# A change to a kernel

A Trainium2 kernel in Tile for eight cores. Each change is traced through the code before it is run; then its result is given, and at the end why.

## The inputs

From the reference program:

~~~python
kernel_name = 'mk_vit_tower_d1_tok_img256_4c2545'
~~~

The reference program's inputs, by name, type and shape, before any split over the cores:

~~~text
x: bfloat16 [16, 3, 512, 512]
L0_tok_W: bfloat16 [256, 768]
L0_tok_b: bfloat16 [256]
L0_attn_w_qkv: bfloat16 [256, 768]
L0_attn_w_out: bfloat16 [256, 256]
L0_attn_b_out: bfloat16 [256]
L0_attn_kan_a: bfloat16 [256]
L0_attn_kan_b: bfloat16 [256]
L0_ffn_sW1: bfloat16 [256, 256]
L0_ffn_sb1: bfloat16 [256]
L0_ffn_sW2: bfloat16 [256, 128]
L0_ffn_sb2: bfloat16 [128]
L0_ffn_sW3: bfloat16 [128, 256]
L0_ffn_sb3: bfloat16 [256]
L0_ffn_eW1: bfloat16 [4, 256, 128]
L0_ffn_eb1: bfloat16 [4, 128]
L0_ffn_eW2: bfloat16 [4, 128, 64]
L0_ffn_eb2: bfloat16 [4, 64]
L0_ffn_eW3: bfloat16 [4, 64, 256]
L0_ffn_eb3: bfloat16 [4, 256]
L0_ffn_gW: bfloat16 [256, 4]
L0_ffn_gb: bfloat16 [4]
~~~

## The kernel

This version passes the check below. Parts that the changes do not touch are left out, as marked.

~~~python
import itertools
from collections import deque
import numpy as np
import ml_dtypes
import concourse.tile as tile
from concourse import bass, mybir
from concourse.kernels.custom_comms.mesh import tile_mesh_allgather_device
F32 = mybir.dt.float32
BF16 = mybir.dt.bfloat16
F16 = mybir.dt.float16
I16 = mybir.dt.int16
I32 = mybir.dt.int32
ACTF = mybir.ActivationFunctionType
ALU = mybir.AluOpType
AX = mybir.AxisListType
PSUM = bass.MemoryType.PSUM
NTOK = 1024
CW = 512
CSC = 65536.0 / (4.0 * np.pi)
WSC = 16.0
MR = 1.5 * 2.0**23 * 2048.0
SINSC = float(2.0 * np.pi / 65536.0 * (1.0 - 1e-6))
PSC = 32.0 ** -0.5
EPS = 1e-5
def input_shard_spec():
    return {"x": (("core_a", "core_b", "hbm"), None, None, None)}
def _consts():
# ... lines 28 to 44 left out
    for p in range(128):
        for s in range(2):
            rr[p, s, 16 * s + p // 8] = 1.0
    mask = np.zeros((128, 4, 8), np.float32)
    for p in range(128):
        mask[p, p // 32, :] = 1.0
    rep = np.zeros((16, 2, 128), np.float32)
    for i in range(16):
        for t in range(2):
            for g in range(4):
                rep[i, t, g * 32 + t * 16 + i] = 1.0
    ident = np.eye(128, dtype=np.float32)
    sel = np.zeros((5, 2, 128), np.float32)
    for e in range(4):
        sel[e, e // 2, (e % 2) * 64:(e % 2) * 64 + 64] = 1.0
    mag = np.zeros((128, 3, 128), np.float32)
    mag[0] = 3072.0
    for p in range(128):
        if (p // 32) % 2 == 0:
            mag[0, 1, p] = 3076.0
        if p >= 64:
            mag[0, 2, p] = 3074.0
    isl = np.zeros((128, 1), np.float32)
    for p in range(128):
        isl[p] = 1.0 if 32 <= p < 64 else 0.0
    tri = np.tile((np.arange(4)[None, :] < np.arange(4)[:, None]).astype(np.float32).reshape(1, 16), (128, 4))
    mask = np.concatenate([mask.reshape(128, 32), isl, tri], axis=1)
    blk = np.zeros((128, 128), np.float32)
    for p in range(128):
        blk[p, 32 * (p // 32):32 * (p // 32) + 32] = 1.0
    h = np.float16
    bf = ml_dtypes.bfloat16
    return dict(ident=ident.astype(bf), mag=mag.reshape(128, 384).astype(h),
                ru=ru.reshape(128, 1024).astype(h), rv=rv.reshape(128, 256).astype(h), rr=rr.reshape(128, 64).astype(bf),
                mask=mask.astype(np.float32), rep=rep.reshape(16, 256).astype(bf),
                sel=sel.reshape(5, 256).astype(bf), blk=blk.astype(bf))
class K:
    def __init__(self, tc, ins, out, dev):
        self.tc, self.nc, self.ins, self.out, self.dev = tc, tc.nc, ins, out, dev
        self.lag = deque()
    def pa(self):
        return self.psa.tile([128, 1024], F32, name="pa")
    def pd(self):
        return self.psd.tile([128, 512], F32, name="pd")
    def mm(self, out, lhsT, rhs, start, stop):
        for ct in range(lhsT.shape[-1] // 32):
            c = slice(32 * ct, 32 * ct + 32)
            self.nc.tensor.matmul(out[c], lhsT=lhsT[:, c], rhs=rhs, start=start, stop=stop,
                                  tile_position=(0, 32 * ct), skip_group_check=True)
    def pump(self, n=1):
        for _ in range(n):
            if self.lag:
                self.lag.popleft()()
    def setup(self):
        nc, ins, C = self.nc, self.ins, self.const
        cs = _consts()
        shapes = dict(ident=BF16, mag=F16, ru=F16, rv=F16, rr=BF16, mask=F32, rep=BF16, sel=BF16, blk=BF16)
        self.t = t = {n: C.tile(list(cs[n].shape), d, name="c_" + n) for n, d in shapes.items()}
        def table(n, eng):
            eng.dma_start(out=t[n][:], in_=nc.inline_tensor(cs[n], name="tab_" + n)[:, :])
        wn, wq = [v[:].rearrange("p a b -> p (a b)")[:, 0:1536].rearrange("p (t k) -> p t k", t=2) for v in self.vt]
        tokb = C.tile([128, 2], BF16, name="tokb")
        ab = C.tile([16, 2, 8, 2], BF16, name="ab")
        self.ones256 = C.tile([128, 128], BF16, name="ones256")
        nc.vector.memset(self.ones256[:], 1.0 / 256.0)
        warm = self.kT[0][:, 0, 0:512]
        nc.vector.memset(warm, 0.0)
        nc.sync.dma_start(out=wn, in_=ins["L0_tok_W"][:, :].rearrange("(t p) k -> p t k", p=128))
        table("ident", nc.scalar)
        self.load_x(0, 0, [nc.sync, nc.scalar])
        self.exp_table()
        with nc.allow_non_contiguous_dma("small bias vectors"):
            nc.gpsimd.dma_start(out=tokb[:], in_=ins["L0_tok_b"][:].rearrange("(t p) -> p t", p=128))
        self.load_x(0, 1, [nc.sync])
        nc.sync.dma_start(out=wq, in_=ins["L0_attn_w_qkv"][:, :].rearrange("(t p) k -> p t k", p=128))
        for q in range(2):
            nc.gpsimd.memset(self.ys[q][64:96, :, CW:], -8192.0)
        table("mag", nc.gpsimd)
        for n, k in enumerate(("L0_attn_kan_a", "L0_attn_kan_b")):
            nc.gpsimd.dma_start(out=ab[:, n, :, :].rearrange("p q r -> p (q r)"),
                                in_=ins[k][:].rearrange("(i w) -> i w", i=16))
        for n in ("rep", "mask", "rv", "ru", "rr"):
            table(n, nc.gpsimd)
        self.id3 = t["ident"][:].rearrange("p (t f) -> p t f", t=1)
        pw = self.pd()
        for _ in range(9):
            nc.tensor.matmul(pw[:], lhsT=self.ones256[:], rhs=warm, start=True, stop=True)
        self.wt = C.tile([96, 8, 2, 128], BF16, name="wt")
        idn = self.id3[:, 0, 0:128]
        wn2 = self.kT[1][:].rearrange("p a b -> p (a b)")[:, 0:1536].rearrange("p (t x i r) -> p t x i r", t=2, x=8, i=2)
        for et, cp in ((0, nc.vector.tensor_copy), (1, nc.scalar.copy)):
            cp(wn2[:, et, :, :, :], wn[:, et, :].rearrange("p (r x i) -> p x i r", x=8, i=2))
        for q in range(2):
            ps = self.pd()
            pb = ps[0:96, :].bitcast(BF16).rearrange("p (x t f) -> p x t f", x=4, t=2)
            for x in range(4):
                for et in range(2):
                    src = wn2[:, et, 4 * q + x, :, :].rearrange("p i r -> p (i r)")
                    nc.tensor.transpose(pb[:, x, et, :], src, idn)
            nc.vector.tensor_copy(self.wt[:, 4 * q:4 * q + 2, :, :], pb[:, 0:2, :, :])
            nc.scalar.copy(self.wt[:, 4 * q + 2:4 * q + 4, :, :], pb[:, 2:4, :, :])
        for _ in range(8):
            nc.tensor.matmul(pw[:], lhsT=self.ones256[:], rhs=warm, start=True, stop=True)
        self.tokb = C.tile([128, 2], F32, name="f_tokb")
        nc.vector.tensor_copy(self.tokb[:], tokb[:])
        self.epst = C.tile([128, 1], F32, name="epst")
        nc.vector.memset(self.epst[:], EPS)
        self.lncs = C.tile([128, 1], F32, name="lncs")
        nc.vector.memset(self.lncs[:], float(np.log(CSC / WSC)))
        self.row4096 = C.tile([128, 512], F16, name="row4096")
        nc.vector.memset(self.row4096[:], 4096.0)
        o = self.ones128 = C.tile([128, 128], BF16, name="ones128")
        nc.vector.memset(o[:], 1.0)
        self.ones32, self.onesr, self.onesr16 = o[:, 0:32], o[0:1, :], o[0:16, :]
        self.wq = C.tile([128, 2, 256], F16, name="wq")
        self.wkd = C.tile([128, 2, 4, 2, 2, 32], F16, name="wkd")
        self.wk = C.tile([128, 2, 256], F16, name="wk")
        self.wv = C.tile([128, 2, 256], F16, name="wv")
        self.wks = C.tile([128, 2, 2, 4, 3, 4, 8], F16, name="wks")
        nc.vector.memset(self.wks[:], 0.0)
        self.wq_in = wq
        self.ab = ab
    def scale_k(self):
        nc, wq = self.nc, self.wq_in
        for et in range(2):
            for tt in range(2):
                src = wq[:, et, 256 + 128 * tt:256 + 128 * tt + 128].rearrange("p (j s r) -> p j s r", j=4, s=4)
                for x in range(2):
                    nc.vector.tensor_scalar_mul(self.wks[:, et, tt, :, x, :, :].rearrange("p s j r -> p j s r"), src, WSC)
        for et in range(2):
            for m in range(2):
                nc.vector.tensor_scalar_mul(
                    self.wkd[:, et, :, :, m, :].rearrange("p h j d -> p (h j) d"),
                    wq[:, et, 256:512].rearrange("p (h d) -> p h d", d=32), WSC)
    def scale_rest(self):
        nc, wq = self.nc, self.wq_in
        for et in range(2):
            for tt in range(2):
                src = wq[:, et, 256 + 128 * tt:256 + 128 * tt + 128].rearrange("p (j s r) -> p j s r", j=4, s=4)
                nc.gpsimd.tensor_scalar_mul(
                    self.wk[:, et, 128 * tt:128 * tt + 128].rearrange("p (s j r) -> p j s r", s=4, j=4), src, -WSC)
            nc.gpsimd.tensor_scalar_mul(self.wv[:, et, :], wq[:, et, 512:768], WSC)
            nc.gpsimd.tensor_scalar_mul(self.wq[:, et, :], wq[:, et, 0:256], WSC)
    def setup2(self):
        nc, ins, C = self.nc, self.ins, self.const
        todo = []
        def vec(name, pat, shape):
            b = C.tile(shape, BF16, name="b_" + name)
            nc.gpsimd.dma_start(out=b[:], in_=pat)
            f = C.tile(shape, F32, name="f_" + name)
            todo.append((f, b))
            return f
        def wload(name, pat, shape):
            b = C.tile(shape, BF16, name="w_" + name)
            nc.gpsimd.dma_start(out=b[:], in_=pat)
            return b
        nc.gpsimd.dma_start(out=self.t["blk"][:], in_=nc.inline_tensor(_consts()["blk"], name="tab_blk")[:, :])
        nc.gpsimd.dma_start(out=self.t["sel"][:], in_=nc.inline_tensor(_consts()["sel"], name="tab_sel")[:, :])
        self.wo = wload("wo", ins["L0_attn_w_out"][:, :].rearrange("(t p) k -> p t k", p=128), [128, 2, 256])
        with nc.allow_non_contiguous_dma("small bias vectors"):
            self.bout = vec("bout", ins["L0_attn_b_out"][:].rearrange("(t p) -> p t", p=128), [128, 2])
            self.sb1 = vec("sb1", ins["L0_ffn_sb1"][:].rearrange("(t p) -> p t", p=128), [128, 2])
# ... lines 207 to 212 left out
        self.ew1 = C.tile([128, 4, 2, 128], BF16, name="ew1")
        self.ew2 = C.tile([128, 4, 64], BF16, name="ew2")
        self.ew3 = C.tile([128, 2, 256], BF16, name="ew3")
        for e in range(4):
            nc.gpsimd.dma_start(out=self.ew1[:, e, :, :], in_=ins["L0_ffn_eW1"][e, :, :].rearrange("(t p) k -> p t k", p=128))
            nc.gpsimd.dma_start(out=self.ew2[:, e, :], in_=ins["L0_ffn_eW2"][e, :, :])
            nc.gpsimd.dma_start(out=self.ew3[64 * (e % 2):64 * (e % 2) + 64, e // 2, :], in_=ins["L0_ffn_eW3"][e, :, :])
        self.gw = wload("gw", ins["L0_ffn_gW"][:, :].rearrange("(t p) k -> p t k", p=128), [128, 2, 4])
        self.gb = wload("gb", ins["L0_ffn_gb"][:].rearrange("(o k) -> o k", o=1), [1, 4])
        self.b3 = C.tile([5, 256], BF16, name="b3")
        nc.gpsimd.dma_start(out=self.b3[0:4, :], in_=ins["L0_ffn_eb3"][:, :])
        nc.gpsimd.dma_start(out=self.b3[4:5, :], in_=ins["L0_ffn_sb3"][:].rearrange("(o k) -> o k", o=1))
        for f, b in todo:
            nc.gpsimd.tensor_copy(f[:], b[:])
    def kan_weights(self):
        nc, ab, C, W = self.nc, self.ab, self.const, self.const
        if True:
            aa = W.tile([16, 2, 16], F32, name="aa")
            abf = ab[:].rearrange("p n q r -> p (n q r)")
            nc.vector.scalar_tensor_tensor(aa[:].rearrange("p n w -> p (n w)"), abf, -1.0, abf, ALU.mult, ALU.max)
            mn = W.tile([16, 16], F32, name="mn")
            nc.vector.tensor_tensor(mn[:], aa[:, 0, :], aa[:, 1, :], ALU.min)
            nc.vector.tensor_tensor(aa[:, 0, :], aa[:, 0, :], aa[:, 1, :], ALU.max)
            nc.vector.scalar_tensor_tensor(mn[:], mn[:], 0.41422, aa[:, 0, :], ALU.mult, ALU.add)
            nc.vector.tensor_reduce(aa[:, 1, 0:1], mn[:], AX.X, ALU.add)
            kb = W.tile([16, 1], BF16, name="kb")
            nc.vector.tensor_scalar_mul(kb[:], aa[:, 1, 0:1], 1.03 * PSC)
            fr = W.tile([16, 2, 2, 8], F32, name="fr")
            nc.vector.tensor_tensor(fr[:, 0, :, :], ab[:, :, :, 1], ab[:, :, :, 0], ALU.add)
            nc.vector.tensor_tensor(fr[:, 1, :, :], ab[:, :, :, 1], ab[:, :, :, 0], ALU.subtract)
            fq = W.tile([16, 2, 2, 2, 4], F32, name="fq")
            for b in range(4):
                hi, lo = fr[:, :, :, 4 + b], fr[:, :, :, 3 - b]
                nc.vector.tensor_tensor(fq[:, :, 0, :, b], hi, lo, ALU.add)
                nc.vector.tensor_tensor(fq[:, :, 1, :, b], hi, lo, ALU.subtract)
            gc = W.tile([16, 2, 2, 2, 4], BF16, name="gc")
            for tA in range(2):
# ... lines 250 to 257 left out
            self.kb = C.tile([128, 1], F32, name="kbound")
# ... lines 259 to 264 left out
            self.wT = C.tile([128, 2, 32], BF16, name="wT")
# ... lines 266 to 269 left out
    def load_x(self, b, c, engs):
        xt = self.big.tile([128, 16, 512], BF16, name="big")
        x = self.ins["x"]
        n = 0
        for ch in range(3):
            src = x[b, ch, 256 * c:256 * c + 256, :].rearrange("(n y) w -> y n w", y=16)
            for r, w in ((16 * ch, 0), (48 + 16 * ch, 1)):
                engs[n % len(engs)].dma_start(out=xt[r:r + 16, :, 0:512 - w], in_=src[:, :, w:])
                n += 1
        self.xt[b, c] = xt
    def embed(self, b, c, hb=None):
        nc = self.nc
        xt = self.xt[b, c]
        sl = slice(CW * c, CW * c + CW)
        for et in range(2):
            ps = self.pd()
            for i in range(8):
                self.mm(ps[:].rearrange("p (n w) -> p n w", n=16), self.wt[:, i, et, :],
                        xt[0:96, :, :].rearrange("p n (w x) -> p n w x", x=16)[:, :, :, 2 * i], i == 0, i == 7)
                yield
            if hb is not None:
                nc.scalar.activation(hb[:, et, :], ps[:], ACTF.Identity, bias=self.tokb[:, et:et + 1])
            if hb is not None and c == 1:
                nc.scalar.activation(self.h[b][:, et, sl], ps[:], ACTF.Identity, bias=self.tokb[:, et:et + 1])
            else:
                nc.vector.tensor_scalar_add(self.h[b][:, et, sl], ps[:], self.tokb[:, et:et + 1])
        yield
    def ln(self, h, hb, n, bias, fast, have=False):
        nc, wk = self.nc, self.work
        if not have:
            if fast:
                nc.scalar.copy(hb, h)
                yield
            else:
                nc.gpsimd.tensor_copy(hb, h)
                yield
                yield
            yield
        pm = self.pd()
        for et in range(2):
            self.mm(pm[:, 0:n], self.ones256[:], hb[:, et, :], et == 0, et == 1)
        hc = wk.tile([128, 2, CW], F32, name="hc")
        sq = wk.tile([128, 2, CW], BF16, name="sq")
        for et in range(2):
            nc.vector.tensor_tensor(hc[:, et, 0:n], h[:, et, :], pm[:, 0:n], ALU.subtract)
            if fast:
                nc.scalar.activation(sq[:, et, 0:n], hc[:, et, 0:n], ACTF.Square)
            else:
                nc.vector.tensor_tensor(sq[:, et, 0:n], hc[:, et, 0:n], hc[:, et, 0:n], ALU.mult)
        for _ in range(4):
            yield
        pv = self.pd()
        for et in range(2):
            self.mm(pv[:, 0:n], self.ones256[:], sq[:, et, 0:n], et == 0, et == 1)
        yield
        lv = wk.tile([128, CW], F32, name="lv")
        nc.scalar.activation(lv[:, 0:n], pv[:, 0:n], ACTF.Ln, bias=self.epst[:])
        rs = lv
        if bias is None:
            nc.scalar.activation(rs[:, 0:n], lv[:, 0:n], ACTF.Exp, scale=-0.5)
        else:
            nc.scalar.activation(rs[:, 0:n], lv[:, 0:n], ACTF.Exp, scale=-0.5, bias=bias[:])
        yield
        self.lnout = hc, rs
    def ln1(self, b, c, fast, hb=None):
        nc, wk = self.nc, self.work
        sl = slice(CW * c, CW * c + CW)
        have = hb is not None
        if not have:
            hb = wk.tile([128, 2, CW], BF16, name="hb", bufs=2)
        yield from self.ln(self.h[b][:, :, sl], hb[:], CW, self.lncs, fast, have)
        hc, rs = self.lnout
        xn = wk.tile([128, 2, CW], F16, name="xn", bufs=2)
        for et in range(2):
            nc.vector.tensor_tensor(xn[:, et, :], hc[:, et, :], rs[:], ALU.mult)
        self.xn[b, c] = xn
        yield
    def kproj_direct(self, b, c):
        nc, wk = self.nc, self.work
        sl = slice(CW * c, CW * c + CW)
        xn = self.xn[b, c]
        ck = self.t["mag"][:, 256:352]
        for t in range(2):
            for s in range(4):
                ps = self.pd()
                for et in range(2):
                    self.mm(ps[0:96, :], self.wks[:, et, t, s, :, :, :].rearrange("p x j r -> p (x j r)"), xn[:, et, :], et == 0, False)
                    yield
                self.mm(ps[0:96, :], ck, self.row4096[:], False, True)
                y = ps[0:96, :].bitcast(I16).rearrange("p (n s) -> p n s", s=2)[:, :, 0]
                hi = wk.tile([128, CW], F16, name="hi", bufs=2)
                nc.vector.tensor_scalar(hi[0:96, :], y, MR, MR, ALU.add, ALU.subtract)
                nc.vector.scalar_tensor_tensor(self.ys[t][0:96, s, sl], y, self.isl[0:96, 0:1], hi[0:96, :], ALU.mult, ALU.subtract)
                yield
    def kproj(self, b, c, fast):
        nc, wk = self.nc, self.work
        sl = slice(CW * c, CW * c + CW)
        xn = self.xn[b, c]
        engs = [nc.sync, nc.gpsimd] if fast else [nc.sync]
        n = 0
        for t in range(2):
            ps = self.pd()
            for et in range(2):
                self.mm(ps[:], self.wk[:, et, 128 * t:128 * t + 128], xn[:, et, :], et == 0, False)
                yield
            self.mm(ps[:], self.t["mag"][:, 0:128], self.row4096[:], False, True)
            y = ps[:].bitcast(I16).rearrange("p (n s) -> p n s", s=2)[:, :, 0]
            hi = wk.tile([128, CW], F16, name="hi", bufs=2)
            lo = wk.tile([128, CW], F16, name="lo", bufs=2)
            nc.vector.tensor_scalar(hi[:], y, MR, MR, ALU.add, ALU.subtract)
            nc.vector.tensor_tensor(lo[:], hi[:], y, ALU.subtract)
            ys = self.ys[t]
            for s in range(4):
                for x, q in ((0, hi), (1, lo)):
                    engs[n % len(engs)].dma_start(out=ys[32 * x:32 * x + 32, s, sl], in_=q[32 * s:32 * s + 32, :])
                    n += 1
            yield
    def qv(self, b, c, fast):
        nc = self.nc
        sl = slice(CW * c, CW * c + CW)
        xn = self.xn[b, c]
        for t in range(2):
            ps = self.pd()
            for et in range(2):
                self.mm(ps[:], self.wq[:, et, 128 * t:128 * t + 128], xn[:, et, :], et == 0, et == 1)
                yield
            qc = self.work.tile([128, CW], BF16, name="qc", bufs=4)
            nc.vector.tensor_scalar_mul(qc[:], ps[:], 1.0 / CSC)
            qa = self.work.tile([128, CW], BF16, name="qa")
            nc.vector.tensor_scalar(qa[:].bitcast(I16), qc[:].bitcast(I16), 0x7FFF, None, ALU.bitwise_and)
            for j in range(4):
                for m in range(2):
                    r = 64 * (j % 2) + 32 * m
                    nc.sync.dma_start(out=self.qz[b][r:r + 32, 4 * t + j, sl], in_=qc[32 * j:32 * j + 32, :])
            yield
            ps = self.pd()
            self.mm(ps[:], self.t["blk"][:], qa[:], True, True)
            nc.vector.tensor_reduce(self.fl[b][:, 2 * c + t:2 * c + t + 1], ps[:], AX.X, ALU.max)
            yield
        for p2 in range(2):
            ps = self.pd()
            for i in range(2):
                kt = 2 * p2 + i
                for et in range(2):
                    self.mm(ps[:, 256 * i:256 * i + 256], xn[:, et, 128 * kt:128 * kt + 128], self.wv[:, et, :], i == 0 and et == 0, et == 1)
                yield
            nc.vector.tensor_scalar_mul(self.vt[b][:, 4 * c + 2 * p2:4 * c + 2 * p2 + 2, :], ps[:].rearrange("p (i f) -> p i f", i=2), 1.0 / CSC)
            yield
    def mc(self, b, c):
        nc = self.nc
        sl = slice(CW * c, CW * c + CW)
        xn = self.xn[b, c]
        for hp2 in range(2):
            pc = self.pa()
            for i in range(2):
                hp = 2 * hp2 + i
                o = pc[:, CW * i:CW * i + CW]
                for et in range(2):
                    self.mm(o, self.wkd[:, et, hp, :, :, :].rearrange("p j m d -> p (j m d)"), xn[:, et, :], et == 0, False)
                self.mm(o, self.t["mag"][:, 128:256], self.row4096[:], False, True)
            y = pc[:].bitcast(I16).rearrange("p (h n s) -> p h n s", h=2, s=2)[:, :, :, 0]
            nc.scalar.activation(self.kT[b][:, 2 * hp2:2 * hp2 + 2, sl], y, ACTF.Sin, scale=SINSC)
            self.pump()
            yield
    def sin_tile(self, pp, name, bufs):
        o = self.uvp.tile([128, 2, CW], BF16, name=name, bufs=bufs)
        y = pp[:].bitcast(I16).rearrange("p (h n s) -> p h n s", h=2, s=2)[:, :, :, 0]
        self.nc.scalar.activation(o[:], y, ACTF.Sin, scale=SINSC)
        return o
    def kan(self, b):
        nc = self.nc
        ru = self.t["ru"][:].rearrange("p (j k f) -> p j k f", j=4, k=2)
        rv = self.t["rv"][:].rearrange("p (j f) -> p j f", j=4)
        rr = self.t["rr"][:].rearrange("p (s f) -> p s f", s=2)
        def T(P, st, g, jj, m):
            v, u = st["v"], st["u"]
            Tt = self.pd()
            for sp in range(2):
                for k in range(2):
                    q = 64 * sp + 32 * k
                    nc.tensor.matmul(Tt[q:q + 32, :], lhsT=self.wT[:, m, :], rhs=u[sp, k][:, jj, :],
                                     start=True, stop=True, tile_position=(0, q))
            z = self.zp.tile([128, CW], BF16, name="z")
            nc.vector.tensor_tensor(z[:], Tt[:], v[:, jj, :], ALU.mult)
            st["z", jj, m] = z
        def R(blk, st, g, hp, sl):
            if g == 0:
                blk["P"] = self.pd()
            P = blk["P"]
            for jj in range(2):
                for m in range(2):
                    q = 32 * (2 * jj + m)
                    nc.tensor.matmul(P[q:q + 32, :], lhsT=rr[:, g, :], rhs=st["z", jj, m][:],
                                     start=(g == 0), stop=(g == 1), tile_position=(0, q), skip_group_check=True)
            if g == 1:
                nc.vector.tensor_tensor(self.kT[b][:, hp, sl], P[:], self.kT[b][:, hp, sl], ALU.mult)
        for c in range(2):
            sl = slice(CW * c, CW * c + CW)
            for hp in range(4):
                t, j0 = hp // 2, 2 * (hp % 2)
                ys = self.ys[t]
                blk = {}
                for g in range(2):
                    st = {"u": {}}
                    for x in range(5):
                        pp = self.pa()
                        sp, k = divmod(max(x - 1, 0), 2)
                        for jj in range(2):
                            for ct in range(4):
                                if x == 0:
                                    w, y = rv[0:96, j0 + jj, 32 * (ct % 2):32 * (ct % 2) + 32], ys[0:96, 2 * g + ct // 2, sl]
                                else:
                                    w, y = ru[0:96, j0 + jj, k, 32 * ct:32 * ct + 32], ys[0:96, 2 * g + sp, sl]
                                nc.tensor.matmul(pp[32 * ct:32 * ct + 32, CW * jj:CW * jj + CW], lhsT=w, rhs=y,
                                                 start=True, stop=True, tile_position=(0, 32 * ct))
                        if x == 0:
                            st["v"] = self.sin_tile(pp, "vb", 2)
                        else:
                            st["u"][sp, k] = self.sin_tile(pp, "ub", 8)
                        self.pump()
                        yield
                    for jj in range(2):
                        for m in range(2):
                            self.lag.append(lambda st=st, g=g, jj=jj, m=m: T(None, st, g, jj, m))
                    self.lag.append(lambda blk=blk, st=st, g=g, hp=hp, sl=sl: R(blk, st, g, hp, sl))
    def attn(self, b):
        nc = self.nc
        def AV(blk, p, kt, t):
# ... lines 498 to 501 left out
            for hl in range(2):
                for jj in range(2):
                    j = 2 * hl + jj
                    h = 4 * t + j
                    nc.tensor.matmul(av[32 * j:32 * j + 32, 0:256], lhsT=self.vt[b][:, kt, 32 * h:32 * h + 32], rhs=v4(p)[:, jj, hl, :],
                                     start=(kt == 0), stop=(kt == 7), tile_position=(0, 32 * j), skip_group_check=True)
            for hl in range(2):
                for jj in range(2):
# ... lines 510 to 512 left out
            if kt == 7:
                rc = self.work.tile([128, 256], F32, name="rc")
# ... lines 515 to 519 left out
        for qc in range(4):
            qs = slice(256 * qc, 256 * qc + 256)
            for t in range(2):
                blk = {"qs": qs, "n": 2 * qc + t}
                for kt in range(8):
                    ks = slice(128 * kt, 128 * kt + 128)
                    S = self.pa()
# ... lines 527 to 533 left out
                    p = self.uvp.tile([128, 2, CW], BF16, name="ub", bufs=8)
# ... lines 535 to 537 left out
                    yield
    def ffn(self, b, off, N, fast=False):
        yield from self.ffn_a(b, off, N, fast)
        yield from self.ffn_b(b, off, N, fast)
    def ffn_a(self, b, off, N, fast=False):
        nc, wk = self.nc, self.work
        nt = N // 128
        sl = slice(off, off + N)
        h2 = wk.tile([128, 2, CW], F32, name="h2")
        hb2 = wk.tile([128, 2, CW], BF16, name="hb", bufs=2)
        for et in range(2):
# ... lines 549 to 556 left out
        xn = wk.tile([128, 2, CW], BF16, name="xn2", bufs=2)
        for et in range(2):
# ... lines 559 to 569 left out
        V = nc.vector
        def small(name, shape, d=F32):
            return wk.tile(shape, d, name=name)
        def bc(a):
            return a[:].rearrange("p (n o) -> p n o", o=1).to_broadcast([128, nt, 4])
# ... lines 575 to 588 left out
        other = pr[:].rearrange("p n (o e) -> p n o e", o=1).to_broadcast([128, nt, 4, 4])
# ... lines 590 to 606 left out
        wt = wk.tile([128, nt, 5], BF16, name="wtt", bufs=2)
# ... lines 608 to 611 left out
    def ffn_b(self, b, off, N, fast=False):
        nc, wk, V = self.nc, self.work, self.nc.vector
        nt = N // 128
        hb2, xn, wt = self.fs[b, off]
        def evac(o, ps, bias, act):
            if act:
                nc.scalar.activation(o, ps, ACTF.Relu, bias=bias)
            else:
                V.tensor_scalar(o, ps, bias, 0.0, ALU.add, ALU.max)
        s1 = wk.tile([128, 2, CW], BF16, name="s1")
# ... lines 622 to 628 left out
        for e in range(4):
# ... lines 630 to 632 left out
            e1 = wk.tile([128, CW], BF16, name="e1", bufs=4)
# ... lines 634 to 640 left out
        wT = wk.tile([5, CW], BF16, name="wTt")
        V.tensor_copy(wT[:, 0:N].rearrange("e (p n) -> e n p", n=nt), ptb[0:5, 0:N].rearrange("e (n p) -> e n p", n=nt))
        yield
        s2 = wk.tile([128, CW], BF16, name="s2")
# ... lines 645 to 649 left out
        g2 = wk.tile([128, 2, CW], BF16, name="g2")
        e2s = []
        for r in range(2):
# ... lines 653 to 658 left out
            e2 = wk.tile([128, CW], BF16, name="e2", bufs=2)
# ... lines 660 to 689 left out
    def exp_table(self):
        self.nc.scalar.preload_act_table_set("natural_log_exp_and_others")
    def drive(self, main, fillers, flush=False):
        todo = [[a, z, st, g, 0] for a, z, st, g in fillers]
        n = 0
        for _ in main:
            n += 1
            for f in list(todo):
                a, z, st, g, _n = f
                if n < a:
                    continue
                want = st * (n - a + 1) / (z - a + 1) if n < z else 1e9
                while f[4] < want:
                    f[4] += 1
                    try:
                        next(g)
                    except StopIteration:
                        todo.remove(f)
                        break
        if flush:
            self.flush()
        for f in todo:
            for _ in f[3]:
                pass
    def flag(self, b):
        nc, wk, C = self.nc, self.work, self.const
        mx = wk.tile([128, 1], F32, name="flm")
        nc.vector.tensor_reduce(mx[:], self.fl[b][:, 0:4], AX.X, ALU.max)
        nc.vector.tensor_scalar(mx[:], mx[:], self.kb[:, 0:1], None, ALU.mult)
        bad = wk.tile([128, 1], BF16, name="flb")
        nc.vector.tensor_scalar(bad[:], mx[:], 64.0, None, ALU.is_le)
        yield
        ps = self.pd()
        self.mm(ps[:, 0:1], self.ones128[:], bad[:], True, True)
        u = C.tile([128, 1], F32, name=f"unsafe{b}")
        nc.vector.tensor_scalar(u[:], ps[:, 0:1], 127.5, None, ALU.is_lt)
        cz = wk.tile([128, 1], F32, name="flz")
        nc.vector.tensor_scalar(cz[:], ps[:, 0:1], 127.5, 2.0**-64, ALU.is_ge, ALU.max)
        ic = C.tile([128, 1], F32, name=f"unscale{b}")
        nc.vector.tensor_scalar(ic[:], u[:], PSC * 2.0**64, PSC, ALU.mult, ALU.max)
        big = wk.tile([128, 1], F32, name="flg")
        nc.vector.tensor_scalar(big[:], u[:], 2.0**96, 1.0, ALU.mult, ALU.max)
        nc.vector.tensor_scalar(self.ones32c[b][:], self.ones32[:], big[:, 0:1], None, ALU.mult)
        for k in range(4):
            q = self.qz[b][:, 2 * k:2 * k + 2, :]
            nc.vector.tensor_scalar(q, q, cz[:, 0:1], None, ALU.mult)
        self.uns[b], self.unscale[b] = u, ic
        yield
    def guard(self):
        nc = self.nc
        cnt = self.const.tile([1, 1], I32, name="cnt_unsafe")
        nc.vector.tensor_tensor(cnt[:], self.uns[0][0:1, :], self.uns[1][0:1, :], ALU.add)
        rv = nc.values_load(cnt[0:1, 0:1], min_val=0, max_val=2)
        with self.tc.If(rv > 0):
            self.attn_max(0)
            for _ in self.ffn(0, 0, 512):
                pass
            self.attn_max(1)
    def attn_max(self, b):
        nc, wk = self.nc, self.work
        for h in range(8):
            for qt in range(8):
                qs = slice(128 * qt, 128 * qt + 128)
                S = self.pa()
                for k in range(2):
                    nc.tensor.matmul(S[:, 512 * k:512 * k + 512], lhsT=self.qz[b][:, h, qs], rhs=self.kT[b][:, h // 2, 512 * k:512 * k + 512], start=True, stop=True)
                mx = wk.tile([128, 1], F32, name="fmx")
                nc.vector.tensor_reduce(mx[:], S[:], AX.X, ALU.max)
                nc.vector.tensor_scalar(mx[:], mx[:], self.unscale[b][:, 0:1], -1.0, ALU.mult, ALU.mult)
                p = self.uvp.tile([128, 2, CW], BF16, name="ub", bufs=8)
                pf = p[:].rearrange("p j q -> p (j q)")
                sm = wk.tile([128, 1], F32, name="fsm")
# ... lines 762 to 768 left out
                pT = self.uvp.tile([128, 2, CW], BF16, name="ub", bufs=8)
                pTf = pT[:].rearrange("p j q -> p (j q)")
                nc.vector.tensor_copy(pTf, tb)
                o = self.pd()
                r = slice(32 * (h % 4), 32 * (h % 4) + 32)
                for kt in range(8):
                    nc.tensor.matmul(o[r, 0:128], lhsT=self.vt[b][:, kt, 32 * h:32 * h + 32], rhs=pTf[:, 128 * kt:128 * kt + 128],
# ... lines 776 to 778 left out
                else:
                    nc.vector.tensor_scalar(self.oS[r, h // 4, qs], o[r, 0:128], self.uns[b][r, 0:1], None, ALU.mult)
    def until(self, gen, mark):
        for x in gen:
            yield
            if x == mark:
                return
    def flush(self):
        while self.lag:
            self.pump()
    def run(self):
        tc, nc = self.tc, self.nc
        P = lambda n, b: tc.sbuf_pool(name=n, bufs=b)
        Q = lambda n, b: tc.psum_pool(name=n, bufs=b)
        with (P("const", 1) as self.const, P("pers", 1) as pers, P("big", 2) as self.big,
              Q("psa", 2) as self.psa, Q("psd", 4) as self.psd):
            self.xt, self.xn, self.fs = {}, {}, {}
            t8 = lambda n: pers.tile([128, 4, NTOK], BF16, name=n)
            self.h = [pers.tile([128, 2, NTOK], F32, name=f"h{b}") for b in range(2)]
            self.vt = [pers.tile([128, 8, 256], BF16, name=f"vt{b}") for b in range(2)]
            self.ys = [pers.tile([128, 4, NTOK], F16, name=f"ys{t}") for t in range(2)]
            self.kT = [t8("kT0"), t8("kT1")]
            pe_act = {mybir.EngineType.PE, mybir.EngineType.Activation}
            self.uns, self.unscale = {}, {}
            self.oS = pers.tile([128, 2, NTOK], BF16, name="oS")
            self.ones32c = [pers.tile([128, 32], BF16, name=f"ones32c{b}") for b in range(2)]
            self.fl = [pers.tile([128, 16], F32, name=f"fl{b}") for b in range(2)]
            self.qz = [pers.tile([128, 8, NTOK], BF16, name="qz0"), None]
            run = lambda *gs: [None for g in gs for _ in g]
            ch = itertools.chain
            def step(g, n):
                for _ in range(n):
                    next(g)
            with P("work", 1) as self.work, P("uvp", 1) as self.uvp, P("zp", 5) as self.zp:
                with tc.manual_schedule(engines=pe_act):
                    with tc.manual_schedule(engines={mybir.EngineType.DVE}):
                        self.setup()
                        self.isl = self.t["mask"][:, 32:33]
                        self.scale_rest()
                        nc.gpsimd.memset(self.qz[0][:], 0.0)
                        self.setup2()
                        nc.gpsimd.memset(self.oS[:], 0.0)
                        hb0 = [self.work.tile([128, 2, CW], BF16, name="hb", bufs=2) for _ in range(2)]
                        run(self.embed(0, 0, hb0[0]))
                        self.load_x(1, 0, [nc.sync])
                        a, e1 = self.ln1(0, 0, True, hb0[0]), self.embed(0, 1, hb0[1])
                        step(a, 1)
                        self.scale_k()
                        step(e1, 8)
                        step(a, 6)
                        kw = self.kan_weights()
                        kp = self.kproj_direct(0, 0)
                        run(e1)
                        self.load_x(1, 1, [nc.sync])
                        run(a)
                        a = self.ln1(0, 1, True, hb0[1])
                        step(kp, 2)
                        step(a, 1)
                        step(kp, 4)
                        run(a)
                        step(kw, 1)
                    self.phases(kp, kw, run, ch)
    def phases(self, kp, kw, run, ch):
        nc = self.nc
        self.drive(ch(self.mc(0, 0), self.kan(0)),
                   [(1, 5, 6, itertools.islice(kp, 6)), (4, 6, 2, kw), (8, 18, 13, kp), (19, 27, 7, self.kproj(0, 1, True)), (30, 35, 3, self.mc(0, 1)),
                    (6, 34, 18, self.embed(1, 0)), (35, 62, 18, self.embed(1, 1)),
                    (28, 53, 15, self.qv(0, 0, False)), (54, 78, 15, self.qv(0, 1, False)), (79, 81, 3, self.flag(0))])
        qk = self.big.tile([128, 16, 512], BF16, name="big")
        self.qz[1] = qk[:].rearrange("p (h i) n -> p h (i n)", i=2)
        nc.gpsimd.memset(self.qz[1], 0.0)
        orr = self.big.tile([128, 16, 512], BF16, name="big")
        orr = orr[:].rearrange("p (i h) (n) -> p i (h n)", i=4)
        self.oT = [orr[:, i, :].rearrange("p (t n) -> p t n", t=2) for i in range(2)]
        self.res = [orr[:, 2 + i, :].rearrange("p (n f) -> p n f", n=8) for i in range(2)]
        f00 = self.ffn(0, 0, 512)
        self.drive(self.attn(0),
                   [(1, 10, 11, self.ln1(1, 0, False)), (11, 17, 7, self.kproj(1, 0, False)),
                    (12, 21, 11, self.ln1(1, 1, False)), (22, 28, 7, self.kproj(1, 1, False)),
                    (18, 40, 15, self.qv(1, 0, False)), (40, 60, 15, self.qv(1, 1, False)), (61, 63, 3, self.flag(1)),
                    (36, 62, 23, self.until(f00, "PRE"))])
        self.drive(ch(self.mc(1, 0), self.mc(1, 1), self.kan(1)), [(3, 60, 26, f00)], True)
        self.guard()
        self.send(0, 0, 512)
        snd = lambda b, o, n: self.act(lambda: self.send(b, o, n))
        self.drive(self.attn(1), [(1, 17, 24, self.ffn_a(0, 512, 512)), (18, 34, 26, ch(self.ffn_b(0, 512, 512), snd(0, 512, 512))),
                                  (36, 50, 24, self.ffn_a(1, 0, 512)), (51, 64, 26, ch(self.ffn_b(1, 0, 512), snd(1, 0, 512))),
                                  (52, 64, 24, self.ffn_a(1, 512, 256))], True)
        self.drive(self.ffn_a(1, 768, 256, True), [(1, 18, 21, ch(self.ffn_b(1, 512, 256, 2), snd(1, 512, 256)))])
        run(self.ffn_b(1, 768, 256, True))
        self.send(1, 768, 256)
    def act(self, f):
        f()
        yield
    def send(self, b, off, N):
# ... lines 874 to 876 left out
        if self.dev:
            nc.sync.dma_start(out=self.out[b, off:off + N, :].rearrange("(p n) e -> p (n e)", n=nt), in_=src)
            return
        grp = [list(range(8))]
        dst = self.out[:, :, :].rearrange("(r b) t e -> b r t e", b=2)[b, :, off:off + N, :].rearrange("r (p n) e -> r p (n e)", n=nt)
        if b == 1:
            flat = lambda x: x[:].rearrange("p h n -> p (h n)").bitcast(BF16)
            every = {0: self.qz[0], 512: self.ys[0], 768: self.ys[1]}[off]
            every = flat(every).rearrange("p (r f) -> p r f", r=8)
            tile_mesh_allgather_device(tc, every, src, "R p f -> S p R f", replica_groups=grp)
            nc.sync.dma_start(out=dst.rearrange("r p f -> p r f"), in_=every)
            return
        every = nc.dram_tensor(f"every{b}_{off}", [8, 128, nt * 256], BF16)
        mine = nc.dram_tensor(f"mine{b}_{off}", [128, nt * 256], BF16)
        nc.sync.dma_start(out=mine[:, :], in_=src)
        tile_mesh_allgather_device(tc, every[:, :, :], mine[:, :], replica_groups=grp)
        nc.sync.dma_start(out=dst, in_=every[:, :, :])
def body(tc, ins, out, dev=False):
    K(tc, ins, out, dev).run()
def kernel(tc, ins, outs):
    body(tc, ins, outs[0])
~~~

## The check

Each version is built for the chip and then run in the instruction-level simulator with its race detector on. The run must end, and the outputs must be finite and agree with the reference within bounds. A version can fail by a data race, a semaphore race, a deadlock, NaN or inf, wrong values, a read of memory that it has not written, or a refusal by the build. The simulator fills memory that was never written with NaN and refuses most reads of bytes that still belong to an earlier tile. Tile gives a tile its slot at its first write; tiles of one tag take their slots in the order in which the code first writes them, while other ready work may be reordered; a deadlock over slots is found when the kernel is built.

## Change 1, to the kernel above

~~~diff
--- before.py
+++ after.py
@@ -151,13 +151,14 @@
         nc.vector.memset(self.epst[:], EPS)
         self.lncs = C.tile([128, 1], F32, name="lncs")
         nc.vector.memset(self.lncs[:], float(np.log(CSC / WSC)))
+        self.quart = C.tile([128, 1], F32, name="quart")
+        nc.vector.memset(self.quart[:], float(np.pi / 2))
         self.row4096 = C.tile([128, 512], F16, name="row4096")
         nc.vector.memset(self.row4096[:], 4096.0)
         o = self.ones128 = C.tile([128, 128], BF16, name="ones128")
         nc.vector.memset(o[:], 1.0)
         self.ones32, self.onesr, self.onesr16 = o[:, 0:32], o[0:1, :], o[0:16, :]
         self.wq = C.tile([128, 2, 256], F16, name="wq")
-        self.wkd = C.tile([128, 2, 4, 2, 2, 32], F16, name="wkd")
         self.wk = C.tile([128, 2, 256], F16, name="wk")
         self.wv = C.tile([128, 2, 256], F16, name="wv")
         self.wks = C.tile([128, 2, 2, 4, 3, 4, 8], F16, name="wks")
@@ -171,11 +172,6 @@
                 src = wq[:, et, 256 + 128 * tt:256 + 128 * tt + 128].rearrange("p (j s r) -> p j s r", j=4, s=4)
                 for x in range(2):
                     nc.vector.tensor_scalar_mul(self.wks[:, et, tt, :, x, :, :].rearrange("p s j r -> p j s r"), src, WSC)
-        for et in range(2):
-            for m in range(2):
-                nc.vector.tensor_scalar_mul(
-                    self.wkd[:, et, :, :, m, :].rearrange("p h j d -> p (h j) d"),
-                    wq[:, et, 256:512].rearrange("p (h d) -> p h d", d=32), WSC)
     def scale_rest(self):
         nc, wq = self.nc, self.wq_in
         for et in range(2):
@@ -349,7 +345,7 @@
         sl = slice(CW * c, CW * c + CW)
         xn = self.xn[b, c]
         ck = self.t["mag"][:, 256:352]
-        for t in range(2):
+        for t in range(1):
             for s in range(4):
                 ps = self.pd()
                 for et in range(2):
@@ -361,7 +357,7 @@
                 nc.vector.tensor_scalar(hi[0:96, :], y, MR, MR, ALU.add, ALU.subtract)
                 nc.vector.scalar_tensor_tensor(self.ys[t][0:96, s, sl], y, self.isl[0:96, 0:1], hi[0:96, :], ALU.mult, ALU.subtract)
                 yield
-    def kproj(self, b, c, fast):
+    def kproj(self, b, c, fast, ts=(0, 1)):
         nc, wk = self.nc, self.work
         sl = slice(CW * c, CW * c + CW)
         xn = self.xn[b, c]
@@ -374,15 +370,35 @@
                 yield
             self.mm(ps[:], self.t["mag"][:, 0:128], self.row4096[:], False, True)
             y = ps[:].bitcast(I16).rearrange("p (n s) -> p n s", s=2)[:, :, 0]
-            hi = wk.tile([128, CW], F16, name="hi", bufs=2)
-            lo = wk.tile([128, CW], F16, name="lo", bufs=2)
-            nc.vector.tensor_scalar(hi[:], y, MR, MR, ALU.add, ALU.subtract)
-            nc.vector.tensor_tensor(lo[:], hi[:], y, ALU.subtract)
-            ys = self.ys[t]
-            for s in range(4):
-                for x, q in ((0, hi), (1, lo)):
-                    engs[n % len(engs)].dma_start(out=ys[32 * x:32 * x + 32, s, sl], in_=q[32 * s:32 * s + 32, :])
-                    n += 1
+            if t in ts:
+                hi = wk.tile([128, CW], F16, name="hi", bufs=2)
+                lo = wk.tile([128, CW], F16, name="lo", bufs=2)
+                nc.vector.tensor_scalar(hi[:], y, MR, MR, ALU.add, ALU.subtract)
+                nc.vector.tensor_tensor(lo[:], hi[:], y, ALU.subtract)
+                ys = self.ys[t]
+                for s in range(4):
+                    for x, q in ((0, hi), (1, lo)):
+                        engs[n % len(engs)].dma_start(out=ys[32 * x:32 * x + 32, s, sl], in_=q[32 * s:32 * s + 32, :])
+                        n += 1
+            st = self.kT[b][:, 2 * t:2 * t + 2, sl].bitcast(I16)
+            nc.vector.tensor_copy(st[:, 1, :], y)
+            nc.vector.scalar_tensor_tensor(st[:, 0, :], st[:, 1, :], -1.0, st[:, 1, :], ALU.mult, ALU.min)
+            yield
+    def mc(self, b, c):
+        nc = self.nc
+        sl = slice(CW * c, CW * c + CW)
+        for t in range(2):
+            dst = self.kT[b][:, 2 * t:2 * t + 2, sl]
+            o = self.uvp.tile([128, 2, CW], BF16, name="ub", bufs=8)
+            y = dst.bitcast(I16)
+            nc.scalar.activation(o[:, 0, :], y[:, 0, :], ACTF.Sin, scale=SINSC, bias=self.quart[:])
+            nc.scalar.activation(o[:, 1, :], y[:, 1, :], ACTF.Sin, scale=-SINSC)
+            for m in range(2):
+                for s in range(4):
+                    for j in range(4):
+                        r = 64 * (j % 2) + 32 * m + 8 * s
+                        nc.sync.dma_start(out=dst[r:r + 8, j // 2, :], in_=o[32 * s + 8 * j:32 * s + 8 * j + 8, m, :])
+            self.pump()
             yield
     def qv(self, b, c, fast):
         nc = self.nc
@@ -414,22 +430,6 @@
                     self.mm(ps[:, 256 * i:256 * i + 256], xn[:, et, 128 * kt:128 * kt + 128], self.wv[:, et, :], i == 0 and et == 0, et == 1)
                 yield
             nc.vector.tensor_scalar_mul(self.vt[b][:, 4 * c + 2 * p2:4 * c + 2 * p2 + 2, :], ps[:].rearrange("p (i f) -> p i f", i=2), 1.0 / CSC)
-            yield
-    def mc(self, b, c):
-        nc = self.nc
-        sl = slice(CW * c, CW * c + CW)
-        xn = self.xn[b, c]
-        for hp2 in range(2):
-            pc = self.pa()
-            for i in range(2):
-                hp = 2 * hp2 + i
-                o = pc[:, CW * i:CW * i + CW]
-                for et in range(2):
-                    self.mm(o, self.wkd[:, et, hp, :, :, :].rearrange("p j m d -> p (j m d)"), xn[:, et, :], et == 0, False)
-                self.mm(o, self.t["mag"][:, 128:256], self.row4096[:], False, True)
-            y = pc[:].bitcast(I16).rearrange("p (h n s) -> p h n s", h=2, s=2)[:, :, :, 0]
-            nc.scalar.activation(self.kT[b][:, 2 * hp2:2 * hp2 + 2, sl], y, ACTF.Sin, scale=SINSC)
-            self.pump()
             yield
     def sin_tile(self, pp, name, bufs):
         o = self.uvp.tile([128, 2, CW], BF16, name=name, bufs=bufs)
@@ -840,9 +840,9 @@
                     self.phases(kp, kw, run, ch)
     def phases(self, kp, kw, run, ch):
         nc = self.nc
-        self.drive(ch(self.mc(0, 0), self.kan(0)),
-                   [(1, 5, 6, itertools.islice(kp, 6)), (4, 6, 2, kw), (8, 18, 13, kp), (19, 27, 7, self.kproj(0, 1, True)), (30, 35, 3, self.mc(0, 1)),
-                    (6, 34, 18, self.embed(1, 0)), (35, 62, 18, self.embed(1, 1)),
+        self.drive(self.kan(0),
+                   [(1, 3, 7, kp), (2, 4, 2, kw), (4, 7, 7, self.kproj(0, 0, True, (1,))), (8, 9, 3, self.mc(0, 0)), (12, 22, 7, self.kproj(0, 1, True)), (28, 33, 3, self.mc(0, 1)),
+                    (8, 34, 18, self.embed(1, 0)), (35, 62, 18, self.embed(1, 1)),
                     (28, 53, 15, self.qv(0, 0, False)), (54, 78, 15, self.qv(0, 1, False)), (79, 81, 3, self.flag(0))])
         qk = self.big.tile([128, 16, 512], BF16, name="big")
         self.qz[1] = qk[:].rearrange("p (h i) n -> p h (i n)", i=2)
~~~

### Trace

1. Hunks in order.
 - `setup`: adds const tile `quart` (4 bytes per partition, memset to pi/2) and drops `wkd` (2048 bytes per partition).
 - `scale_k`: drops the writes of `wkd`.
 - `kproj_direct`: `for t in range(1)`, so only `wks[..., 0, ...]` and `ys[0]` are used.
 - `kproj`: new `ts`; the hi/lo/DMA block runs only for `t in ts`. Every t then stages int16 phases into `kT[b][:, 2t:2t+2, sl]`.
 - `mc`: rewritten. It reads the staged `kT`, writes a "ub" tile of `uvp`, and sends 32 DMAs per t back into `kT`. The old `mc` is removed.
 - `phases`: main is `self.kan(0)` alone, and the fillers are retimed.

2. `quart` and `wkd`. Is `quart` written before use? `nc.vector.memset(self.quart[:], float(np.pi / 2))` runs in `setup`, long before `mc`. It is a [128,1] F32 bias, which ACTIVATE takes as a per-partition operand. Printed readers of `wkd` were only `scale_k` and the old `mc`, both gone. Space shrinks.

3. Phases in the new `mc`. `wk` is scaled by `-WSC`, so the low 16 bits hold y = -k/2 modulo one turn. The old constants were 3076 for m=0 and 3072 for m=1; the difference 4*4096 = 16384 is a quarter of 65536, so m=0 was cos and m=1 was sin. The new sine half is Sin with `scale=-SINSC`, giving sin(k/2). The new cosine half uses `ALU.mult, ALU.min` with -1, giving min(-y, y) = -|y|, and sin(pi/2 - |y|) is cos(k/2). For y = -32768 the product is 32768 inside the fp32 ALU and the minimum -32768 fits int16. The values hold.

4. Layout of the scatter. `wk` columns are "(s j r)", so partition 32s+8j+r holds head j, dimension 8s+r. The target is `r = 64 * (j % 2) + 32 * m + 8 * s` in slice `j // 2`. For t=1, s=3, j=3, m=1: source 120..127, target 64+32+24 = 120..127 in hp 3. For s=0, j=1, m=0: source 8..15, target 64..71. The old column order "(j m d)" gives the same places.

5. In-place use of `kT`. The DMAs overwrite staging that the two activations read. They also read `o`, which both activations write, so Tile's tracked dependences place them after both activations. Slices 2t:2t+2 differ between t=0 and t=1. No unordered overwrite is visible.

6. Trips of the fillers. `kp` now yields 4*3 = 12 times. `step(kp, 2)` and `step(kp, 4)` take six, so s=0 and s=1 of `ys[0]` are written before the drive. `kan(0)` at n=1 reads s = 0 and 1 with g=0. At n=1 `kp` wants 7/3 and takes three steps, which writes s=2; at n=3 it is drained, and g=1 starts at n=6. `kw` ends by n=4, while the first T, a reader of `wT`, is pumped at n=6. `kproj(0, 0, True, (1,))` ends by n=7 and `mc(0, 0)` starts at n=8, wanting 3/2, so two steps. R of hp 0 for g=1 is pumped from n=11 on. `mc(0, 1)` ends by n=33, before c=1 starts at n=41. These orders hold.

7. Slots of "ub" (8). Can `mc` tiles lock the ring? Group 0 takes tiles 1-4, group 1 takes 5 and 6 by n=8, and `mc(0, 0)` takes 7 and 8. Its two pumps finish group 0's lag, so tile 9 reuses a freed slot. Group 1's tiles are 5, 6, 9, 10. Tile 13, x=3 of group 2, may have to wait for tile 5. Group 1's fourth T is pumped just after that `sin_tile`. That T on TensorE reads only older `u` tiles and does not need the waiting activation, and x=3's matmuls use a `psa` slot freed by an earlier Sin. So at worst ScalarE waits and then proceeds. The lag depth of `attn` before `mc(1, 0)` rests on left-out lines; no cycle shows.

8. Operands. VectorE's staging copy reads one PSUM tensor and writes SBUF. The `scalar_tensor_tensor` has both tensor inputs in SBUF starting at partition 0, so they share a quadrant as the Trainium skill's VectorE page asks. GpSimd touches no PSUM. No refusal appears.

9. Who now writes all of `ys[1]` for columns 0:512? `kan` reads `ys[0:96, 2 * g + ct // 2, sl]`, 96 partitions. Before the change `kproj_direct` with t=1 wrote `self.ys[t][0:96, s, sl]`, including rows 64..95. Their weights in `wks` were zero and `ck` gave 3074 against 3072, so y = 2*4096 = 8192 and the stored value was -8192.
 Now t=1 comes from `kproj`, whose DMAs go to `ys[32 * x:32 * x + 32, s, sl]` with x = 0 and 1 only: rows 0..31 and 32..63.

10. Does an initial fill cover rows 64..95? The only one printed is `nc.gpsimd.memset(self.ys[q][64:96, :, CW:], -8192.0)`. With CW = 512 that is columns 512..1023. It served `kproj(0, 1, ...)`, and batch 1 reuses constant rows left by batch 0. Columns 0..511 of rows 64..95 in `ys[1]` now have no writer in the printed code before `kan` reads them. `ys` is a `pers` tile that no staging view uses: `wn` and `wq` live in `vt`, `warm` and `wn2` in `kT`. The omitted part of `setup2` sits among bias and weight loads and shows no sign of `ys`.

11. First read. Groups take five yields each; hp=2, c=0, g=0 is the fifth group, starting at n=21 with x=0, jj=0, ct=0: rhs `ys[1][0:96, 0, 0:512]`. Rows 64..95 were never written, so the operand holds the fill NaN. Any rv weight there, zero included, yields NaN in PSUM. Taking the low int16 half could hide it (the low half of a 0x7fc00000 NaN is 0), so an output might stay finite but wrong; the offending read comes earlier. No schedule supplies the bytes.

12. Weighing. Arithmetic, scatter, ordering and slots of the new path close on the printed lines. The missing constant rows are certain on every schedule, and batch 1's hp 2 and 3 at c=0 repeat them. The forecast is a matmul in `kan(0)` reading never-written SBUF in `ys[1][64:96, :, 0:512]`; NaN on the way is the nearest other description.

Verdict before the run: it reads memory that it has not written, or goes out of bounds (chance of passing: 3 in 100).

### Result

The version read memory that it had not written, or went out of bounds.

~~~text
concourse.bass_interp.WorkerFailure: Worker process crashed during simulation: 1 (exit code 1), 2 (exit code 1), 3 (exit code 1), 4 (exit code 1), 5 (exit code 1), 6 (exit code 1), 7 (exit code 1), 8 (exit code 1)
Worker 1 raised RuntimeError: Attempt to read data for sbuf tensor ys1_114 (id: 11) accessed memory that's partially uninitialized
(The other workers' errors are in this exception's `raised`, and on stderr.)
~~~

## Trying a fix

Steps 9 to 11 of the trace found it. The message's `ys1_114` is `self.ys[1]`, and "partially uninitialized" fits an operand `ys[0:96, ...]` whose rows 0..63 are written but whose rows 64..95 in columns 0:512 are not. `for t in range(1)` set it off.

~~~diff
--- before.py
+++ after.py
@@ -119,5 +119,5 @@
         nc.sync.dma_start(out=wq, in_=ins["L0_attn_w_qkv"][:, :].rearrange("(t p) k -> p t k", p=128))
         for q in range(2):
-            nc.gpsimd.memset(self.ys[q][64:96, :, CW:], -8192.0)
+            nc.gpsimd.memset(self.ys[q][64:96, :, CW * (1 - q):], -8192.0)
         table("mag", nc.gpsimd)
         for n, k in enumerate(("L0_attn_kan_a", "L0_attn_kan_b")):
~~~

For q=1 the fill starts at column 0, so all 1024 columns of rows 64..95 hold -8192, the value `kproj_direct` used to store there. For q=0 it still starts at 512, since `kproj_direct` writes the rest. No tile or space is added, and the DMAs of `kproj` touch only rows 0..63. The remaining risk is a fault that the early stop hid in the rewritten `mc`, or its values. Chance of passing: 85 in 100.

The patched version passed the check.

The run confirms the cause and the patch: with `CW * (1 - q):` the check passes, though the patched version was not run on a chip. The patch cures the fault, because it supplies the constant rows instead of hiding the read. It gives up no part of the change. Batch 1 reads the same rows of `ys[1]`, so the one fill serves both batches.

## Why change 1 failed

The rule is the check's: a matmul's read of memory never written is refused, and a matmul over 96 partitions needs a writer for each of them. In the original kernel two writers shared rows 64..95 of `ys[1]` before `kan` reads them: the bounded memset, and the t=1 pass of `kproj_direct` for the other half of the columns.

On a chip the matmul would take whatever bytes those rows hold where -8192 is meant. How far that changes the result depends on the `rv` and `ru` weights for those rows, which are in left-out lines.

The trace in hindsight. The forecast was right, and by the real cause. Steps 9 to 11 decided it.

Step 2 counts `scale_k` among the readers of `wkd` and calls it gone; `scale_k` only wrote `wkd`, and the function stays without those writes. The old `mc` was the only printed reader, so the conclusion holds.

One loose detail is in step 6, "R of hp 0 for g=1 is pumped from n=11 on". Group 1's queue opens at n=11, but its four T calls take n=11 to 14, so that R comes at n=15. The order concluded there still holds, since `mc(0, 0)` is issued by n=9.

Step 5 says too much of the reads of `o`. A DMA with m=0 reads only `o[..., 0, :]`, which the first activation alone writes. Where such a DMA goes to `dst[..., 1, :]`, it must follow the second activation because it overwrites the staging which that one reads; where it goes to `dst[..., 0, :]`, it needs only the first. The conclusion that no unordered overwrite is visible holds.

Step 10 relied on left-out `setup2` lines; the message bears it out. Step 7 left the lag depth of `attn` open; the patched version keeps that code and passed, which settles that no slot deadlock follows. No second fault showed.

To carry over. When a producer is swapped for one that writes fewer partitions, list the rows and columns the consumer reads and find a writer for each, constant rows included. A memset bounded to half the columns may have counted on the old producer for the other half.
